# A change to a kernel

A Trainium2 kernel in raw Bass. Each change is traced through the code before it is run; then its result is given, and at the end why.

## The inputs

The reference program's inputs, by name, type and shape:

~~~text
x: float32 [8, 512, 512]
ctx_1024: float32 [8, 77, 512]
mask_SxS2_bk1: bool [512, 77]
mask_BxS2_bf0: bool [8, 77]
L0_attn_W_in: float32 [2048, 512]
L0_attn_W_conv: float32 [1024, 1, 4]
L0_attn_b_conv: float32 [1024]
L0_attn_W_xproj: float32 [64, 1024]
L0_attn_W_dt: float32 [1024, 32]
L0_attn_b_dt: float32 [1024]
L0_attn_A_log: float32 [1024, 16]
L0_attn_D: float32 [1024]
L0_attn_W_out: float32 [512, 1024]
L0_xattn_Wq: float32 [512, 512]
L0_xattn_bq: float32 [512]
L0_xattn_Wk: float32 [512, 512]
L0_xattn_bk: float32 [512]
L0_xattn_Wv: float32 [512, 512]
L0_xattn_bv: float32 [512]
L0_xattn_Wo: float32 [512, 512]
L0_xattn_bo: float32 [512]
L0_ffn_W_r: float32 [512, 512]
L0_ffn_W_k: float32 [512, 512]
L0_ffn_W_v: float32 [512, 512]
L0_ffn_mu_r: float32 [512]
L0_ffn_mu_k: float32 [512]
~~~

## The kernel

This version passes the check below. Parts that the changes do not touch are left out, as marked.

~~~python
import concourse.bass as bass
from concourse import mybir
from contextlib import ExitStack
FP32 = mybir.dt.float32
U8 = mybir.dt.uint8
ALU = mybir.AluOpType
ACT = mybir.ActivationFunctionType
AX = mybir.AxisListType
P = 128
EPS = 1e-5
def mamba_pass(nc, shared, ident, xres, mv, x, x_t, c_dram, w_u, w_res, w_conv, b_conv, w_x, w_dt, a_log, d_skip, w_out, ident_d, x1,
               ctx_t, wk, wv, bk, wq, k_dram, v_dram):
    NB, T, DM = x.shape
    DI = w_u.shape[2]
    NS = a_log.shape[2]
    KT = DM // P
    ND = DI // P
    TT = T // P
    TAPS = w_conv.shape[2]
    TP = TAPS - 1
    DTR = 32
    B0, C0 = DTR + 1, P // 2 + DTR + 1
    NU = NS // 2
    NC = NU // 2
    H = P // 2
    NG = NB * ND
    TOTAL = NG * NU
    AHEAD = 3
    BY_DVE, BY_ACT = (0, 3), (1, 2, 4, 5, 6, 7)
    DECAYS = ((3,), (4,), (5,), (6,), (7,), (), (8, 9), (10,))
    EARLY = 4
    FIRST_U = (0, 2, 4, 5, 6)
    TWO_U = (0, 1, 4)
    MOST = (5, 5, 6, 6)
    NR = 12
    MERGES = 3
    SUMS = (6, 7)
    NSUM = len(SUMS)
    BANK_A, BANK_B = 6, 7
    LAST = NB - 1
    NK = ctx_t.shape[2] // NB
    CTX_PARTS = ((0, 3 * NK), (3 * NK, 6 * NK), (6 * NK, NB * NK))
    V_SLOTS = ((0, 5), (1, 1), (1, 5), (2, 1), (3, 1), (4, 1), (4, 5), (5, 1))
    ctx = ExitStack()
    with ctx:
        def sb(name, shape, dt=FP32):
            return ctx.enter_context(nc.sbuf_tensor("mamba_" + name, shape, dt))
        def sem(name):
            return ctx.enter_context(nc.semaphore(name))
# ... lines 50 to 60 left out
        eps, tick, ones, rstd = small[:, 0:1], small[:, 1:2], small[:, 2:3], small[:, 4:4 + TT]
# ... lines 62 to 74 left out
        ps = ctx.enter_context(nc.psum_tensor("ps", [P, 8, T], FP32))
# ... lines 76 to 130 left out
        v_proj, v_taken = sem("v_proj"), sem("v_taken")
# ... lines 132 to 138 left out
        def ctx_part(i):
            n0, n1 = CTX_PARTS[i]
            return wx[:].rearrange("p d q -> p (d q)")[:, 0:KT * (n1 - n0)].rearrange("p (k n) -> p k n", k=KT)
        def k_rest(j):
            w = 2 * NK
            return vst[j // 3][:, (j % 3) * w:(j % 3 + 1) * w]
# ... lines 145 to 147 left out
        def wu_tile(n):
            if 2 <= n < ND:
                r, half = NR - 4 + n // 2 - 1, n % 2
                return ring[:, r, half, :].rearrange("p (k q) -> p k q", k=KT)
            return wu[n % 2]
        def in_blocks(row):
            return row.rearrange("p (i b t) -> p i b t", i=2, b=TT)
        def y_bank(g):
            return 4 + g % 2
        def o1_bank(tb):
            return BANK_A if tb in (1, 2) else BANK_B
        def dt_bank(b, d):
            return d if b == 0 and d < 2 else 4 + d % 2
# ... lines 161 to 163 left out
            def load_wu(n):
                sp.wait_ge(u_proj, n - ND + 1 if n < ND + 2 else n - 1)
                j = n % ND
                sp.dma_start(wu[n % 2][:], w_u[:, :, j * P:(j + 1) * P]).then_inc(wu_loaded[n % 2], 16)
            def load_first_wu(j):
                sp.dma_start(wu_tile(j)[:], w_u[:, :, j * P:(j + 1) * P]).then_inc(wu_first[j], 16)
            def load_wres(g):
                if g >= 2:
                    sp.wait_ge(r_proj, g - 1)
                sp.dma_start(wres[g % 2][:], w_res[g % ND]).then_inc(wres_loaded[g % 2], 16)
            def load_xt(b):
                if b >= 2:
                    sp.wait_ge(r_proj, (b - 1) * ND)
                sp.dma_start(xt[b % 2][:], x_t[b]).then_inc(xt_loaded[b % 2], 16)
            def store_c(b):
                sp.wait_ge(xdbl_ready, b + 1)
                if b >= 1:
                    for p in range(NC):
                        sp.wait_ge(c_loaded[p], 16 * b)
                sp.dma_start(c_dram, xdbl[C0:C0 + NS, :]).then_inc(c_stored, 16)
            def load_c(b, p):
                if b >= 1:
                    sp.wait_ge(c_done, (b * ND - 1) * NU + 2 * p + 2)
                if p == 0:
                    sp.wait_ge(c_stored, 16 * (b + 1))
                sp.dma_start(c_row[:, 4 * p:4 * p + 4, :],
                             c_dram[4 * p:4 * p + 4, :].unsqueeze(0).broadcast_to([P, 4, T])
                             ).then_inc(c_loaded[p], 16)
            def load_ctx(i):
                if i == 0:
                    sp.wait_ge(x_proj, NB)
                else:
                    sp.wait_ge(v_proj, 3 * i)
                n0, n1 = CTX_PARTS[i]
                sp.dma_start(ctx_part(i), ctx_t[:, :, n0:n1]).then_inc(ctx_loaded[i], 16)
            def load_wv():
                sp.wait_ge(r_proj, LAST * ND)
                sp.dma_start(wv_s[:], wv).then_inc(wv_loaded, 16)
                sp.wait_ge(tap_last, NG)
                sp.dma_start(bcv[:, 0:KT], bk).then_inc(bk_loaded, 16)
            def load_wk():
                sp.wait_ge(o2_proj, LAST * TT)
                sp.dma_start(wk_s, wk).then_inc(wk_loaded, 16)
                sp.dma_start(ctx_u[:, :, 0:6 * NK], ctx_t[:, :, 0:6 * NK]).then_inc(wk_loaded, 16)
            def store_v(i):
                sp.wait_ge(v_taken, i + 1)
                sp.dma_start(v_dram[i], vst[i % 2][0:NK, :]).then_inc(v_stored[i % 2], 16)
            def store_k():
                for j in range(KT):
                    sp.wait_ge(k_taken, j + 1)
                    sp.dma_start(k_dram[:, j, 0:6 * NK], kst[:, j, 0:6 * NK]).then_inc(k_stored, 16)
                for j in range(KT):
                    sp.wait_ge(k_taken, KT + j + 1)
                    sp.dma_start(k_dram[:, j, 6 * NK:], k_rest(j)).then_inc(k_stored, 16)
            def load_next():
                sp.wait_ge(dbu_ready, TOTAL)
                nq = KT * DM
                sp.dma_start(shared[:, 0:nq], wq.rearrange("p k q -> p (k q)")).then_inc(next_loaded, 16)
                sp.wait_ge(stored, 16 * TT)
                for tb in range(TT):
                    sp.dma_start(shared[:, nq + tb * DM:nq + (tb + 1) * DM], x1[0, tb * P:(tb + 1) * P, :]
                                 ).then_inc(next_loaded, 16)
            def store(b, tb):
                sp.wait_ge(normed, b * TT + tb + 1)
                sp.dma_start(x1[b, tb * P:(tb + 1) * P, :], xres[:, tb, :]).then_inc(stored, 16)
            def load_x(b):
                if b >= 1:
                    sp.wait_ge(stored, 16 * TT * b)
                for tb in range(TT):
                    sp.dma_start(xres[:, tb, :], x[b, tb * P:(tb + 1) * P, :]).then_inc(x_loaded, 16)
# ... lines 234 to 336 left out
            def b_columns(b):
                pe.wait_ge(xdbl_ready, b + 1)
                for tb in range(TT):
                    for i in range(2):
                        t0 = (i * TT + tb) * H
                        m = nc.tensor.matmul(ps[i * H:(i + 1) * H, BANK_A, tb * P:tb * P + NS], xdbl[:, t0:t0 + H],
                                             ident[:, B0:B0 + NS], start=True, stop=True, tile_position=(0, i * H))
                m.then_inc(bt_proj, 1)
# ... lines 345 to 429 left out
            def y_transposes(g):
                pe.wait_ge(yt_ready, g + 1)
                pe.wait_ge(du_ready, g + 1)
                for tb in range(TT):
                    m = nc.tensor.matmul(ps[:, y_bank(g), tb * P:(tb + 1) * P], y_t[:, tb * P:(tb + 1) * P], ident[:],
                                         is_transpose=True, start=False, stop=(tb == TT - 1), skip_group_check=True)
                m.then_inc(y_back, 1)
# ... lines 437 to 457 left out
            def out_second(b, tb, bank, ds):
                for d in ds:
                    pe.wait_ge(yg_ready, b * ND + d + 1)
                    m = nc.tensor.matmul(ps[:, bank, :], u[b % 2][:, d, tb * P:(tb + 1) * P], wout[:, d, :],
                                         start=(d == MOST[tb]), stop=(d == ND - 1))
                if ds[-1] == ND - 1:
                    m.then_inc(o2_proj, 1)
# ... lines 465 to 479 left out
            def k_context(j, bank):
                if j == 0:
                    pe.wait_ge(v_taken, NB)
                    pe.wait_ge(wk_loaded, 32)
                for kt in range(KT):
                    m = nc.tensor.matmul(ps[:, bank, 0:6 * NK], wk_s[:, kt, j * P:(j + 1) * P], ctx_u[:, kt, 0:6 * NK],
                                         start=(kt == 0), stop=(kt == KT - 1))
                m.then_inc(k_proj, 1)
            def k_context_rest(j, bank, n0):
                for kt in range(KT):
                    m = nc.tensor.matmul(ps[:, bank, n0:n0 + 2 * NK], wk_s[:, kt, j * P:(j + 1) * P],
                                         ctx_part(2)[:, kt, :], start=(kt == 0), stop=(kt == KT - 1))
                m.then_inc(k_proj, 1)
# ... lines 493 to 602 left out
            def exp_tables():
                nc.scalar.preload_act_table_set("natural_log_exp_and_others")
# ... lines 605 to 616 left out
            def silu_u(n):
                b, j = n // ND, n % ND
                act.wait_ge(taps, TP * (n + 1))
                nc.scalar.activation(u[b % 2][:, j, :], u[b % 2][:, j, :], ACT.Silu).then_inc(u_ready, 1)
            def take_xdbl(b):
                act.wait_ge(x_proj, b + 1)
                if b >= 1:
                    act.wait_ge(c_stored, 16 * b)
                nc.scalar.activation(xdbl[:], ps[:, BANK_A, :], ACT.Identity,
                                     bias=ones[:]).then_inc(xdbl_ready, 1)
            def softplus(b, d):
                act.wait_ge(dt_proj, b * ND + d + 1)
                nc.scalar.activation(delta[:, d % EARLY, :], ps[:, dt_bank(b, d), :], ACT.Softplus).then_inc(delta_ready, 1)
            def take_vt(g):
                act.wait_ge(vt_proj, g + 1)
                nc.scalar.copy(v_t[g % 2][:], ps[:, y_bank(g - 1), :]).then_inc(vt_ready, 1)
# ... lines 633 to 647 left out
            def take_res(g):
                act.wait_ge(r_proj, g + 1)
                if g >= 2:
                    act.wait_ge(yg_ready, g - 1)
                nc.scalar.activation(gate[g % 2][:], ps[:, BANK_B, :], ACT.Silu).then_inc(r_taken, 1)
            def scale_skip(g):
                b, d = g // ND, g % ND
                act.wait_ge(yt_ready, g + 1)
                nc.scalar.activation(ps[:, y_bank(g), :], u[b % 2][:, d, :], ACT.Copy,
                                     scale=dsk[:, d:d + 1]).then_inc(du_ready, 1)
            def take_yt(g):
                act.wait_ge(summed, (g + 1) * NSUM)
                if g >= 1:
                    act.wait_ge(y_back, g)
                nc.scalar.copy(y_t[:], ps[:, y_bank(g), :]).then_inc(yt_ready, 1)
# ... lines 663 to 744 left out
            def take_v(i):
                act.wait_ge(v_proj, i + 1)
                if i >= 2:
                    act.wait_ge(v_stored[i % 2], 16 * (i // 2))
                nc.scalar.copy(vst[i % 2][0:NK, :], ps[0:NK, BANK_A, :]).then_inc(v_taken, 1)
            def take_k(j, bank):
                act.wait_ge(k_proj, j + 1)
                nc.scalar.activation(kst[:, j, 0:6 * NK], ps[:, bank, 0:6 * NK], ACT.Identity,
                                     bias=bcv[:, j:j + 1]).then_inc(k_taken, 1)
            def take_k_rest(j, bank, n0):
                act.wait_ge(k_proj, KT + j + 1)
                nc.scalar.activation(k_rest(j), ps[:, bank, n0:n0 + 2 * NK], ACT.Identity,
                                     bias=bcv[:, j:j + 1]).then_inc(k_taken, 1)
            def norm(b, tb):
                act.wait_ge(shifted, b * TT + tb + 1)
                nc.scalar.activation(xres[:, tb, :], xres[:, tb, :], ACT.Identity, bias=mv[:, tb, 1:2],
                                     scale=rstd[:, tb:tb + 1]).then_inc(normed, 1)
# ... lines 762 to 803 left out
            def take_bcol(b):
                dve.wait_ge(bt_proj, b + 1)
                if b >= 2:
                    dve.wait_ge(diag_act, len(BY_ACT) * (b - 1))
                nc.vector.tensor_copy(b_col[:], ps[:, BANK_A, :].rearrange("p (a c) -> p a c", a=TT)[:, :, 0:NS]
                                      ).then_inc(bcol_ready, 1)
            def make_diag(b, k):
                dve.wait_ge(bcol_ready, b + 1)
                if b >= 1:
                    dve.wait_ge(dbu_ready, (b * ND - 1) * NU + k + 1)
                nc.vector.tensor_tensor(diag_b[:, :, k], eye2[:].unsqueeze(1).unsqueeze(3).broadcast_to([P, TT, H, 2]),
                                        b_col[:, :, 2 * k:2 * k + 2].unsqueeze(2).broadcast_to([P, TT, H, 2]),
                                        ALU.mult).then_inc(diag_ready, 1)
# ... lines 817 to 826 left out
            def gate_y(g):
                b, d = g // ND, g % ND
                dve.wait_ge(r_taken, g + 1)
                dve.wait_ge(y_back, g + 1)
                nc.vector.tensor_tensor(u[b % 2][:, d, :], ps[:, y_bank(g), :], gate[g % 2][:],
                                        ALU.mult).then_inc(yg_ready, 1)
            def add_first(b, tb):
                if tb == 0:
                    dve.wait_ge(x_loaded, 16 * TT * (b + 1))
                dve.wait_ge(o1_proj, b * TT + tb + 1)
                nc.vector.tensor_tensor(xres[:, tb, :], ps[:, o1_bank(tb), :], xres[:, tb, :],
                                        ALU.add).then_inc(z1_done, 1)
# ... lines 839 to 914 left out
        def _(pool):
            def make_v(g):
                b, d = g // ND, g % ND
                pool.wait_ge(delta_ready, g + 1)
                pool.wait_ge(u_ready, g + 1)
                if g >= 1:
                    pool.wait_ge(vt_proj, g)
                nc.gpsimd.tensor_tensor(v[:].rearrange("p b i t -> p i b t"), in_blocks(delta[:, d % EARLY, :]),
                                        in_blocks(u[b % 2][:, d, :]), ALU.mult).then_inc(v_ready, 1)
            def times_c(q):
                g, k = q // NU, q % NU
                if g % ND == 0 and k % 2 == 0:
                    pool.wait_ge(c_loaded[k // 2], 16 * (g // ND + 1))
                pool.wait_ge(scanned, q + 1)
                nc.gpsimd.tensor_tensor(ring[:, q % NR], ring[:, q % NR], c_row[:, 2 * k:2 * k + 2, :],
                                        ALU.mult).then_inc(c_done, 1)
            def merge(g, p):
                src, dst = (g * NU + 2 * p) % NR, (g * NU + 2 * p + 2) % NR
                pool.wait_ge(c_done, g * NU + 2 * p + 4)
                if p >= 1:
                    pool.wait_ge(merged[p - 1], 16 * (g + 1))
                nc.gpsimd.dma_start(ring[:, dst:dst + 2], ring[:, src:src + 2], accum_op=ALU.add).then_inc(merged[p], 16)
            pool.wait_ge(wx_loaded, 16)
            nc.gpsimd.tensor_copy(wx[:, :, C0:C0 + NS], wx[:, :, B0 + NS:B0 + 2 * NS]).then_inc(wx_spread, 1)
            pool.wait_ge(wx_spread, 1)
            nc.gpsimd.tensor_copy(wx[:, :, H:H + DTR + 1], wx[:, :, 0:DTR + 1]).then_inc(wx_spread, 1)
            pool.wait_ge(consts, 5)
            make_v(0)
            for g in range(NG):
                for k in range(NU):
                    if k == 0 and g + 1 < NG:
                        make_v(g + 1)
                    times_c(g * NU + k)
                    if k == 1 and g >= 1:
                        merge(g - 1, 2)
                    if k in (3, 6):
                        merge(g, k // 4)
            merge(NG - 1, 2)
def cross_attention_ffn_pass(nc, shared, ident, xres, mv_last, x1, k_dram, v_dram, attn_mask, pad_mask, wo, bq, bv, bo,
                             wr, wkf, wvf, mu_r, mu_k, out):
    NB, T, DM = x1.shape
    NK = v_dram.shape[1]
    KT = DM // P
    TT = T // P
    DK = 32
    NH = DM // DK
    HB = P // DK
    HW = HB * NK
    SCALE = 1.0 / DK ** 0.5
    MASKED = -3e38
    LIVE = -1e38
    FRONT, FFN, ATTEND = 2 * KT, 3 * KT, NH + KT
    ROW_A = FRONT + FFN + ATTEND
    ROW_V = TT * KT + TT + TT
    def front_a(b):
        return 0 if b == 0 else FRONT if b == 1 else b * ROW_A - FFN
    def q_a(b, j):
        if b == 1:
            return front_a(1) + KT + j + (ATTEND if j >= 2 else 0)
        return front_a(b) + KT + j + (KT if b > 0 and j >= 2 else 0)
    def x2_a(b):
        return LAST_A if b == NB - 1 else ROW_A - FFN + FRONT if b == 0 else front_a(b + 1) + KT + 2
    def ffn_a(b):
        return LAST_A if b == NB - 1 else (b + 1) * ROW_A - FFN + FRONT
    def attend_a(b):
        return b * ROW_A + FRONT + (KT + 2 if b == 0 else 0)
    def scores_v(b):
        return 0 if b == 0 else b * ROW_V - TT
    def out_v(b):
        return b * ROW_V + TT * KT
    LAST_A, LAST_V = attend_a(NB - 1) + ATTEND, out_v(NB - 1) + TT
    ctx = ExitStack()
    with ctx:
        def sb(name, shape, dt=FP32):
            return ctx.enter_context(nc.sbuf_tensor("xf_" + name, shape, dt))
        def sem(name):
            return ctx.enter_context(nc.semaphore("xf_" + name))
        def wait_at_least(eng, s, value):
            if not (isinstance(value, int) and value <= 0):
                eng.wait_ge(s, value)
        wo_s, wr_s, wkf_s, wvf_s = (sb(n, [P, KT, DM]) for n in ("wo", "wr", "wkf", "wvf"))
        wq_s = shared[:, 0:KT * DM].rearrange("p (k q) -> p k q", k=KT)
        k_t = sb("k_t", [P, KT, NB * NK])
# ... lines 998 to 1001 left out
        kf = ot = sb("kf", [P, KT, T])
# ... lines 1003 to 1005 left out
        x2t = sb("x2t", [P, KT, T + 1])
        xr, xk = sb("xr", [P, KT, T]), sb("xk", [P, KT, T])
        r_s = sb("r_s", [P, TT, DM])
        bo_s, bv_s = sb("bo_s", [P, DM]), sb("bv_s", [P, DM])
        bq_s, mur, muk, omr, omk = (sb(n, [P, KT]) for n in ("bq", "mur", "muk", "omr", "omk"))
# ... lines 1011 to 1016 left out
        st6, mv, rstd = sb("st6", [P, TT, 6]), sb("mv", [P, TT, 2]), sb("rstd", [P, TT])
        gst6, gmv, grstd = sb("gst6", [P, TT, 6]), sb("gmv", [P, TT, 2]), sb("grstd", [P, TT])
        rstd_last = sb("rstd_last", [P, TT])
        def x_tile(b):
            return xres if b == NB - 1 else xn[b % 3]
        ps = ctx.enter_context(nc.psum_tensor("xf_ps", [P, 8, T], FP32))
        q_loaded = sem("q_loaded")
        k_loaded = sem("k_loaded")
        v_loaded = sem("v_loaded")
        wo_loaded = sem("wo_loaded")
        w_loaded = sem("w_loaded")
        x_loaded = [sem(f"x_loaded{i}") for i in range(3)]
        last_ln, last_rstd, last_normed = sem("last_ln"), sem("last_rstd"), sem("last_normed")
        zeroed = sem("zeroed")
        consts = sem("consts")
        a_filled, a_taken = sem("a_filled"), sem("a_taken")
        v_filled, v_taken = sem("v_filled"), sem("v_taken")
        biased = sem("biased")
        v_here = sem("v_here")
        masked = sem("masked")
        topped = sem("topped")
        centred = sem("centred")
        exped = sem("exped")
        shares = sem("shares")
        probs = sem("probs")
        scaled = sem("scaled")
        mixed = sem("mixed")
        squared = sem("squared")
        z2_stats = sem("z2_stats")
        rstd2_ln, rstd2 = sem("rstd2_ln"), sem("rstd2")
# ... lines 1047 to 1059 left out
        def _(sp):
            def load(b):
                for tb in range(TT):
                    sp.dma_start(xn[b % 3][:, tb, :], x1[b, tb * P:(tb + 1) * P, :]).then_inc(x_loaded[b % 3], 16)
            def store(b):
                for tb in range(TT):
                    sp.wait_ge(normed3, b * TT + tb + 1)
                    sp.dma_start(out[b, tb * P:(tb + 1) * P, :], x_tile(b)[:, tb, :]).then_inc(stored, 16)
            for dst, src in q_loads:
                sp.dma_start(dst, src).then_inc(q_loaded, 16)
            sp.dma_start(k_t[:], k_dram).then_inc(k_loaded, 16)
            for dst, src in v_loads:
                sp.dma_start(dst, src).then_inc(v_loaded, 16)
            sp.dma_start(wo_s[:], wo).then_inc(wo_loaded, 16)
            load(1)
            for dst, src in loads:
                sp.dma_start(dst, src).then_inc(w_loaded, 16)
            load(2)
            for b in range(NB):
                store(b)
                if b + 3 < NB - 1:
                    sp.wait_ge(stored, (b + 1) * (16 * TT))
                    load(b + 3)
            sp.wait_ge(stored, NB * TT * 16)
        @block.tensor
        def _(pe):
            def a_bank(a):
                wait_at_least(pe, a_taken, a - 4)
            def v_bank(v):
                wait_at_least(pe, v_taken, v - 4)
            def product_a(a, i, lhs_t, rhs):
                a_bank(a + (i + 1))
                for kt in range(KT):
                    m = nc.tensor.matmul(ps[:, (a + i) % 4, :], lhs_t(kt), rhs(kt), start=(kt == 0),
                                         stop=(kt == KT - 1))
                m.then_inc(a_filled, 1)
            def product_v(v, i, lhs_t, rhs):
                v_bank(v + (i + 1))
                for kt in range(KT):
                    m = nc.tensor.matmul(ps[:, 4 + i % 4, :], lhs_t(kt), rhs(kt), start=(kt == 0), stop=(kt == KT - 1))
                m.then_inc(v_filled, 1)
            def transposed(a, i, source):
                a_bank(a + (i + 1))
                for tb in range(TT):
                    m = nc.tensor.transpose(ps[:, (a + i) % 4, tb * P:(tb + 1) * P], source[:, tb, i * P:(i + 1) * P],
                                            ident[:])
                m.then_inc(a_filled, 1)
            def x1_transposes(b):
                if b == NB - 1:
                    pe.wait_ge(last_normed, TT)
                elif b > 0:
                    pe.wait_ge(x_loaded[b % 3], (b // 3 + (b % 3 > 0)) * (16 * TT))
                for kt in range(KT):
                    transposed(front_a(b), kt, x_tile(b))
            def q_product(b, j):
                if j == 0:
                    pe.wait_ge(a_taken, front_a(b) + KT)
                product_a(q_a(b, j), 0, lambda kt: wq_s[:, kt, j * P:(j + 1) * P], lambda kt: x1t[:, kt, :])
            def x2_transposes(b):
                pe.wait_ge(normed2, b * TT + TT)
                for kt in range(KT):
                    transposed(x2_a(b), kt, x_tile(b))
            def scores(b, tb):
                v = scores_v(b)
                if tb == 0:
                    pe.wait_ge(a_taken, q_a(b, KT - 1) + 1)
                for j in range(KT):
                    for i in range(HB):
# ... lines 1128 to 1134 left out
                        if j == KT - 1:
                            m.then_inc(v_filled, 1)
            def ffn_k(b, a, j):
                a_bank(a + (KT + j + 1))
                for kt in range(KT):
                    if j == 0:
                        pe.wait_ge(mixed, b * (2 * KT) + kt + 1)
                    m = nc.tensor.matmul(ps[:, (a + j) % 4, :], wkf_s[:, kt, j * P:(j + 1) * P], xk[:, kt, :],
                                         start=(kt == 0), stop=(kt == KT - 1))
                m.then_inc(a_filled, 1)
            def ffn_r(a, tb):
                product_a(a, 2 * KT + tb, lambda kt: xr[:, kt, tb * P:(tb + 1) * P], lambda kt: wr_s[:, kt, :])
            def ffn_v(b, v):
                pe.wait_ge(squared, b * KT + KT)
                for tb in range(TT):
                    product_v(v, tb, lambda kt: kf[:, kt, tb * P:(tb + 1) * P], lambda kt: wvf_s[:, kt, :])
            def last_out(a, v):
                def x2_columns(tb):
                    pe.wait_ge(normed2, (NB - 1) * TT + tb + 1)
                    for kt in range(KT):
                        a_bank(LAST_A + (kt + 1))
                        m = nc.tensor.transpose(ps[:, (LAST_A + kt) % 4, tb * P:(tb + 1) * P],
                                                x_tile(NB - 1)[:, tb, kt * P:(kt + 1) * P], ident[:])
                        if tb == TT - 1:
                            m.then_inc(a_filled, 1)
                for tb in range(TT):
                    v_bank(v + (tb + 1))
                    for kt in range(KT):
                        if tb == 0 and kt >= KT - 2:
                            pe.wait_ge(a_taken, a + ATTEND + kt - (KT - 1))
                        m = nc.tensor.matmul(ps[:, 4 + tb, :], ot[:, kt, tb * P:(tb + 1) * P], wo_s[:, kt, :],
                                             start=(kt == 0), stop=(kt == KT - 1))
                    m.then_inc(v_filled, 1)
                    if tb >= 2:
                        x2_columns(tb - 2)
                for tb in (TT - 2, TT - 1):
                    x2_columns(tb)
            def attend(b):
                a, v = attend_a(b), out_v(b)
                n = 0
                def values(j, n):
                    pe.wait_ge(a_taken, a + ends[j])
                    a_bank(a + (n + 1))
                    for i in range(HB):
                        h = j * HB + i
                        m = nc.tensor.matmul(ps[i * DK:(i + 1) * DK, (a + n) % 4, :], v_cur[0:NK, h * DK:(h + 1) * DK],
                                             pt[0:NK, h % (2 * HB), :], start=True, stop=True,
                                             tile_position=(0, i * DK))
                    m.then_inc(a_filled, 1)
                if b == 0:
                    pe.wait_ge(wo_loaded, 16)
                pe.wait_ge(probs, b * TT + TT)
                pe.wait_ge(v_here, b + 1)
                ends = []
                for j in range(KT):
                    for i in range(HB):
                        h = j * HB + i
                        a_bank(a + (n + 1))
                        for tb in range(TT):
                            m = nc.tensor.transpose(ps[0:NK, (a + n) % 4, tb * P:(tb + 1) * P], pr[:, tb, h, :], ident[:])
                        m.then_inc(a_filled, 1)
                        n += 1
                    ends.append(n)
                    if j >= 1:
                        values(j - 1, n)
                        n += 1
                values(KT - 1, n)
                if 0 < b < NB - 1:
                    x1_transposes(b + 1)
                if b == NB - 1:
                    last_out(a, v)
                    return
                for kts, ready in ((range(KT - 1), ATTEND - 1), (range(KT - 1, KT), ATTEND)):
                    pe.wait_ge(a_taken, a + ready)
                    for tb in range(TT):
                        if kts[0] == 0:
                            v_bank(v + (tb + 1))
                        for kt in kts:
                            m = nc.tensor.matmul(ps[:, 4 + tb, :], ot[:, kt, tb * P:(tb + 1) * P], wo_s[:, kt, :],
                                                 start=(kt == 0), stop=(kt == KT - 1))
                        if kts[-1] == KT - 1:
                            m.then_inc(v_filled, 1)
            def row(b):
                if b != 1:
                    q_product(b, 0)
                    q_product(b, 1)
                if b > 1:
                    x2_transposes(b - 1)
                q_product(b, 2)
                q_product(b, 3)
                if b == 1:
                    x2_transposes(0)
                if b > 0:
                    a = ffn_a(b - 1)
                    for tb in range(TT - 1):
                        ffn_k(b - 1, a, tb)
                        scores(b, tb)
                    ffn_k(b - 1, a, KT - 1)
                    pe.wait_ge(mixed, (b - 1) * (2 * KT) + 2 * KT)
                    ffn_r(a, 0)
                    scores(b, TT - 1)
                    for tb in range(1, TT):
                        ffn_r(a, tb)
                    ffn_v(b - 1, scores_v(b) + TT * KT)
                else:
                    pe.wait_ge(k_loaded, 16)
                    for tb in range(TT):
                        scores(b, tb)
                        if tb == 2:
                            x1_transposes(1)
                    q_product(1, 0)
                    q_product(1, 1)
                    pe.wait_ge(w_loaded, 16 * len(loads))
                attend(b)
            x1_transposes(0)
            for b in range(NB):
                row(b)
            for j in range(KT):
                ffn_k(NB - 1, LAST_A, j)
            pe.wait_ge(mixed, NB * (2 * KT))
            for tb in range(TT):
                ffn_r(LAST_A, tb)
            ffn_v(NB - 1, LAST_V)
        @block.scalar
        def _(act):
            def exp_tables():
                nc.scalar.preload_act_table_set("natural_log_exp_and_others")
            def front_x(b):
                a = front_a(b)
                for kt in range(KT):
                    act.wait_ge(a_filled, a + (kt + 1))
                    nc.scalar.copy(x1t[:, kt, :], ps[:, kt, :]).then_inc(a_taken, 1)
            def take_q(b, j):
                a = q_a(b, j)
                act.wait_ge(a_filled, a + 1)
                nc.scalar.activation(qt[:, j, :], ps[:, a % 4, :], ACT.Identity,
                                     bias=bq_s[:, j:j + 1]).then_inc(a_taken, 1)
            def rstd_of(stats, n, var, dst, ln_done, done, b):
                act.wait_ge(stats, b * n + n)
                nc.scalar.activation(dst[:], var[:, :, 1], ACT.Ln, bias=eps[:]).then_inc(ln_done, 1)
                act.wait_ge(ln_done, b + 1)
                nc.scalar.activation(dst[:], dst[:], ACT.Exp, scale=-0.5).then_inc(done, 1)
            def take_x2(b):
                a = x2_a(b)
                for kt in range(KT):
                    act.wait_ge(a_filled, a + (kt + 1))
                    nc.scalar.copy(x2t[:, kt, 1:], ps[:, (a + kt) % 4, :]).then_inc(a_taken, 1)
            def scale_x2(b, dst, mu, kts):
                a = x2_a(b)
                for kt in kts:
                    act.wait_ge(a_taken, a + (kt + 1))
                    nc.scalar.activation(dst[:, kt, :], x2t[:, kt, 1:], ACT.Copy,
                                         scale=mu[:, kt:kt + 1]).then_inc(scaled, 1)
            def exp(b, tb):
                act.wait_ge(centred, b * TT + tb + 1)
                nc.scalar.activation(pr[:, tb], pr[:, tb], ACT.Exp).then_inc(exped, 1)
            def take_k(a, j):
                act.wait_ge(a_filled, a + (KT + j + 1))
                nc.scalar.activation(kf[:, j, :], ps[:, j, :], ACT.Relu).then_inc(a_taken, 1)
            def take_r(a, tb):
                act.wait_ge(a_filled, a + (2 * KT + tb + 1))
                nc.scalar.activation(r_s[:, tb, :], ps[:, tb, :], ACT.Sigmoid).then_inc(a_taken, 1)
            def rstd_block(stats, var, dst, ln_done, done, tb):
                act.wait_ge(stats, (NB - 1) * (2 * TT) + 2 * tb + 2)
                nc.scalar.activation(dst[:, tb:tb + 1], var[:, tb, 1:2], ACT.Ln, bias=eps[:]).then_inc(ln_done, 1)
                act.wait_ge(ln_done, NB - 1 + tb + 1)
                nc.scalar.activation(dst[:, tb:tb + 1], dst[:, tb:tb + 1], ACT.Exp, scale=-0.5).then_inc(done, 1)
            def rstd_ffn(b):
                rstd_of(z3_stats, 2 * TT, gmv, grstd, rstd3_ln, rstd3, b)
            def attend(b, before):
                a = attend_a(b)
                n = 0
                def values(j, n):
                    act.wait_ge(a_filled, a + (n + 1))
                    nc.scalar.copy(ot[:, j, :], ps[:, (a + n) % 4, :]).then_inc(a_taken, 1)
                for j in range(KT):
                    for i in range(HB):
                        h = j * HB + i
                        act.wait_ge(a_filled, a + (n + 1))
                        nc.scalar.copy(pt[0:NK, h % (2 * HB), :], ps[0:NK, (a + n) % 4, :]).then_inc(a_taken, 1)
                        n += 1
                    if j == 0 and before:
                        rstd_ffn(b - 1)
                    if j >= 1:
                        values(j - 1, n)
                        n += 1
                values(KT - 1, n)
            def rstd_of_last():
                nc.scalar.activation(rstd_last[:], mv_last[:, :, 1], ACT.Ln, bias=eps[:]).then_inc(last_ln, 1)
                act.wait_ge(last_ln, 1)
                nc.scalar.activation(rstd_last[:], rstd_last[:], ACT.Exp, scale=-0.5).then_inc(last_rstd, 1)
            def row(b):
                if b != 1:
                    front_x(b)
                if b == 0:
                    act.wait_ge(q_loaded, 16 * len(q_loads))
                    act.wait_ge(consts, 5)
                    act.wait_ge(zeroed, 1)
                    rstd_of_last()
                if b > 0:
                    rstd_of(z2_stats, 2 * TT, mv, rstd, rstd2_ln, rstd2, b - 1)
                if b != 1:
                    take_q(b, 0)
                    take_q(b, 1)
                else:
                    take_q(b, 2)
                    take_q(b, 3)
                if b > 0:
                    take_x2(b - 1)
                    scale_x2(b - 1, xk, muk, range(KT))
                if b != 1:
                    take_q(b, 2)
                if b > 0:
                    scale_x2(b - 1, xr, mur, (0, 1))
                if b != 1:
                    take_q(b, 3)
                if b > 0:
                    scale_x2(b - 1, xr, mur, (2, 3))
                for tb in range(TT):
                    exp(b, tb)
                    if b == 0 and tb == 1:
                        front_x(1)
                    if b == 0 and tb >= 2:
                        take_q(1, tb - 2)
                    if b > 0 and tb < 2:
                        take_k(ffn_a(b - 1), 2 * tb)
                        take_k(ffn_a(b - 1), 2 * tb + 1)
                if b > 0:
                    for tb in range(TT):
                        take_r(ffn_a(b - 1), tb)
                    exp_tables()
                attend(b, b > 0)
            exp_tables()
            for b in range(NB):
                row(b)
            for tb in range(TT):
                rstd_block(z2_stats, mv, rstd, rstd2_ln, rstd2, tb)
            take_x2(NB - 1)
            scale_x2(NB - 1, xk, muk, range(KT))
            scale_x2(NB - 1, xr, mur, range(KT))
            for j in range(KT):
                take_k(LAST_A, j)
            for tb in range(TT):
                take_r(LAST_A, tb)
            exp_tables()
            for tb in range(TT):
                rstd_block(z3_stats, gmv, grstd, rstd3_ln, rstd3, tb)
        @block.vector
        def _(dve):
            dve.wait_ge(q_loaded, 16 * len(q_loads))
            nc.vector.tensor_scalar(am[:], am_u[:], MASKED, None, ALU.mult).then_inc(consts, 1)
            nc.vector.tensor_scalar(pm[:], pm_u[:], MASKED, None, ALU.mult).then_inc(consts, 1)
            nc.vector.tensor_scalar(omr[:], mur[:], -1.0, 1.0, ALU.mult, ALU.add).then_inc(consts, 1)
            nc.vector.tensor_scalar(omk[:], muk[:], -1.0, 1.0, ALU.mult, ALU.add).then_inc(consts, 1)
            nc.vector.memset(eps[:], EPS).then_inc(consts, 1)
            dve.wait_ge(consts, 5)
            dve.wait_ge(zeroed, 1)
            def mix(b, which):
                dst, om = ((xk, omk), (xr, omr))[which]
                for kt in range(KT):
                    dve.wait_ge(scaled, b * (2 * KT) + (which * KT + kt + 1))
                    nc.vector.scalar_tensor_tensor(dst[:, kt, :], x2t[:, kt, 0:T], om[:, kt:kt + 1], dst[:, kt, :],
                                                   ALU.mult, ALU.add).then_inc(mixed, 1)
            def shares_of(b, tb):
                n = (b * TT + tb) * 3
                dve.wait_ge(exped, b * TT + tb + 1)
                nc.vector.tensor_reduce(total[:, tb], pr[:, tb], AX.X, ALU.add).then_inc(shares, 1)
                dve.wait_ge(shares, n + 1)
                nc.vector.scalar_tensor_tensor(total[:, tb], top[:, tb], LIVE, total[:, tb], ALU.is_gt,
                                               ALU.mult).then_inc(shares, 1)
                dve.wait_ge(shares, n + 2)
                nc.vector.reciprocal(total[:, tb], total[:, tb]).then_inc(shares, 1)
            def weigh_first(tb):
                dve.wait_ge(shares, tb * 3 + 3)
                nc.vector.tensor_tensor(pr[:, tb], pr[:, tb], total[:, tb].unsqueeze(2).broadcast_to([P, NH, NK]),
                                        ALU.mult).then_inc(probs, 1)
            def softmax(b, first):
                v = scores_v(b)
# ... lines 1413 to 1417 left out
                for tb in range(TT):
                    for i in range(HB):
                        dve.wait_ge(v_filled, v + (tb * HB + i + 1))
                        nc.vector.scalar_tensor_tensor(
                            pr[:, tb].rearrange("p (j i) n -> p i j n", i=HB)[:, i],
                            ps[:, 4 + i, 0:HW].rearrange("p (j n) -> p j n", j=KT), SCALE,
                            mask[:, tb, :].unsqueeze(1).broadcast_to([P, KT, NK]),
                            ALU.mult, ALU.add).then_inc(v_taken, 1)
                    dve.wait_ge(v_taken, v + (tb + 1) * KT)
                    nc.vector.tensor_reduce(top[:, tb], pr[:, tb], AX.X, ALU.max).then_inc(topped, 1)
                    if tb >= 1:
# ... lines 1429 to 1438 left out
            def norms(b, stats_mv, rs, ready, done):
                dve.wait_ge(ready, b + 1)
                for tb in range(TT):
                    nc.vector.tensor_scalar(x_tile(b)[:, tb, :], x_tile(b)[:, tb, :], stats_mv[:, tb, 0:1],
                                            rs[:, tb:tb + 1], ALU.subtract, ALU.mult).then_inc(done, 1)
            def norm_block(stats_mv, rs, ready, done, tb):
                dve.wait_ge(ready, NB - 1 + tb + 1)
                nc.vector.tensor_scalar(x_tile(NB - 1)[:, tb, :], x_tile(NB - 1)[:, tb, :], stats_mv[:, tb, 0:1],
                                        rs[:, tb:tb + 1], ALU.subtract, ALU.mult).then_inc(done, 1)
            def ffn_out(b, a, v):
                dve.wait_ge(a_taken, a + FFN)
                for tb in range(TT):
                    dve.wait_ge(v_filled, v + (tb + 1))
                    nc.vector.tensor_tensor(r_s[:, tb, :], r_s[:, tb, :], ps[:, 4 + tb, :], ALU.mult
                                            ).then_inc(v_taken, 1)
                    dve.wait_ge(v_taken, v + (tb + 1))
                    nc.vector.tensor_tensor(x_tile(b)[:, tb, :], x_tile(b)[:, tb, :], r_s[:, tb, :],
                                            ALU.add).then_inc(z3, 1)
                    dve.wait_ge(z3, b * TT + tb + 1)
                    nc.vector.bn_stats(gst6[:, tb, :], x_tile(b)[:, tb, :]).then_inc(z3_stats, 1)
                    dve.wait_ge(z3_stats, b * (2 * TT) + 2 * tb + 1)
                    nc.vector.tensor_copy(tick[:], eps[:])
                    nc.vector.bn_aggr(gmv[:, tb, :], gst6[:, tb, :]).then_inc(z3_stats, 1)
                    if b == NB - 1 and tb >= 1:
                        norm_block(gmv, grstd, rstd3, normed3, tb - 1)
                if b == NB - 1:
                    norm_block(gmv, grstd, rstd3, normed3, TT - 1)
            def attention_out(b):
                v = out_v(b)
                for tb in range(TT):
                    dve.wait_ge(v_filled, v + (tb + 1))
                    if tb == 0:
                        dve.wait_ge(biased, b * TT + TT)
                    nc.vector.tensor_tensor(x_tile(b)[:, tb, :], x_tile(b)[:, tb, :], ps[:, 4 + tb, :],
                                            ALU.add).then_inc(v_taken, 1)
                    dve.wait_ge(v_taken, v + (tb + 1))
                    nc.vector.bn_stats(st6[:, tb, :], x_tile(b)[:, tb, :]).then_inc(z2_stats, 1)
                    dve.wait_ge(z2_stats, b * (2 * TT) + 2 * tb + 1)
                    nc.vector.tensor_copy(tick[:], eps[:])
                    nc.vector.bn_aggr(mv[:, tb, :], st6[:, tb, :]).then_inc(z2_stats, 1)
                    if b == NB - 1 and tb >= 1:
                        norm_block(mv, rstd, rstd2, normed2, tb - 1)
                if b == NB - 1:
                    norm_block(mv, rstd, rstd2, normed2, TT - 1)
            def norms_of_last():
                dve.wait_ge(last_rstd, 1)
                for tb in range(TT):
                    nc.vector.tensor_scalar(xres[:, tb, :], xres[:, tb, :], mv_last[:, tb, 0:1], rstd_last[:, tb:tb + 1],
                                            ALU.subtract, ALU.mult).then_inc(last_normed, 1)
            def row(b):
                if b > 0:
                    norms(b - 1, mv, rstd, rstd2, normed2)
                softmax(b, b == 0)
                if b == 2:
                    norms_of_last()
                if b > 0:
                    ffn_out(b - 1, ffn_a(b - 1), scores_v(b) + TT * KT)
                    norms(b - 1, gmv, grstd, rstd3, normed3)
                attention_out(b)
            for b in range(NB):
                row(b)
            mix(NB - 1, 0)
            mix(NB - 1, 1)
            ffn_out(NB - 1, LAST_A, LAST_V)
        @block.gpsimd
        def _(pool):
            nc.gpsimd.memset(x2t[:, :, 0:1], 0.0).then_inc(zeroed, 1)
            pool.wait_ge(v_loaded, 16 * len(v_loads))
            def prepare(b):
                pool.wait_ge(a_filled, attend_a(0) + ATTEND if b == 1 else front_a(b) + KT)
                for tb in range(TT):
                    nc.gpsimd.tensor_tensor(x_tile(b)[:, tb, :], x_tile(b)[:, tb, :], bo_s[:],
                                            ALU.add).then_inc(biased, 1)
                nc.gpsimd.tensor_tensor(v_cur[0:NK, :], v_all[0:NK, b, :], bv_s[0:NK, :], ALU.add).then_inc(v_here, 1)
            def centre(b, tb):
                pool.wait_ge(topped, b * TT + tb + 1)
                nc.gpsimd.tensor_tensor(pr[:, tb], pr[:, tb], top[:, tb].unsqueeze(2).broadcast_to([P, NH, NK]),
                                        ALU.subtract).then_inc(centred, 1)
            def weigh(b, tb):
                pool.wait_ge(shares, (b * TT + tb) * 3 + 3)
                nc.gpsimd.tensor_tensor(pr[:, tb], pr[:, tb], total[:, tb].unsqueeze(2).broadcast_to([P, NH, NK]),
                                        ALU.mult).then_inc(probs, 1)
            def squares(b, js):
                for j in js:
                    pool.wait_ge(a_taken, ffn_a(b) + (KT + j + 1))
                    nc.gpsimd.tensor_tensor(kf[:, j, :], kf[:, j, :], kf[:, j, :], ALU.mult).then_inc(squared, 1)
            for b in range(NB):
                prepare(b)
                centre(b, 0)
                centre(b, 1)
                weigh(b, 0)
                if b > 0:
                    squares(b - 1, (0, 1))
                centre(b, 2)
                weigh(b, 1)
                centre(b, 3)
                if b > 0:
                    squares(b - 1, (2, 3))
                    weigh(b, 2)
                    weigh(b, 3)
            squares(NB - 1, range(KT))
def decoder_layer(nc, t, out):
    x = t["x"]
    ns = t["a_log"].shape[2]
    c_dram = nc.dram_tensor("c_rows", (ns, x.shape[1]), FP32).ap()
    x1 = nc.dram_tensor("x1", x.shape, FP32).ap()
    nb, nk, dm = x.shape[0], t["pad_mask"].shape[1], x.shape[2]
    k_dram = nc.dram_tensor("k_heads", (P, dm // P, nb * nk), FP32).ap()
    v_dram = nc.dram_tensor("v_heads", (nb, nk, dm), FP32).ap()
    ctx = ExitStack()
    with ctx:
        shared = ctx.enter_context(nc.sbuf_tensor("shared", [P, x.shape[1] // P * ns * (P // 2)], FP32))
        ident = ctx.enter_context(nc.sbuf_tensor("ident_both", [P, P], FP32))
        xres = ctx.enter_context(nc.sbuf_tensor("x_rows", [P, x.shape[1] // P, dm], FP32))
        mv = ctx.enter_context(nc.sbuf_tensor("x_stats", [P, x.shape[1] // P, 2], FP32))
# ... lines 1554 to 1558 left out
def kernel(**inputs):
# ... lines 1560 to 1563 left out
    def blocks(w, p=P):
        return np.ascontiguousarray(w.reshape(w.shape[0] // p, p, -1).transpose(1, 0, 2))
# ... lines 1566 to 1601 left out
    t = {n: nc.dram_tensor(n, v.shape, mybir.dt.from_np(v.dtype), kind="ExternalInput").ap()
         for n, v in arrays.items()}
    out = nc.dram_tensor("out", a["x"].shape, FP32, kind="ExternalOutput").ap()
# ... lines 1605 to 1608 left out
~~~

## The check

Each version is built for the chip and then run in the instruction-level simulator with its race detector on. The run must end, and the outputs must be finite and agree with the reference within bounds. A version can fail by a data race, a semaphore race, a deadlock, NaN or inf, wrong values, a read of memory that it has not written, or a refusal by the build. The simulator fills memory that was never written with NaN and refuses most reads of bytes that still belong to an earlier tile.

## Change 1, to the kernel above

~~~diff
--- before.py
+++ after.py
@@ -982,6 +982,9 @@
         return 0 if b == 0 else b * ROW_V - TT
     def out_v(b):
         return b * ROW_V + TT * KT
+    HALF, PAIRS = T // 2, KT // 2
+    def half_of(h):
+        return slice(h * HALF, (h + 1) * HALF)
     LAST_A, LAST_V = attend_a(NB - 1) + ATTEND, out_v(NB - 1) + TT
     ctx = ExitStack()
     with ctx:
@@ -1027,6 +1030,7 @@
         w_loaded = sem("w_loaded")
         x_loaded = [sem(f"x_loaded{i}") for i in range(3)]
         last_ln, last_rstd, last_normed = sem("last_ln"), sem("last_rstd"), sem("last_normed")
+        half_scaled, half_mixed = sem("half_scaled"), sem("half_mixed")
         zeroed = sem("zeroed")
         consts = sem("consts")
         a_filled, a_taken = sem("a_filled"), sem("a_taken")
@@ -1148,14 +1152,32 @@
                 pe.wait_ge(squared, b * KT + KT)
                 for tb in range(TT):
                     product_v(v, tb, lambda kt: kf[:, kt, tb * P:(tb + 1) * P], lambda kt: wvf_s[:, kt, :])
+            def last_k(j, h):
+                t0 = j % 2 * HALF
+                for kt in range(KT):
+                    if j == 0:
+                        pe.wait_ge(half_mixed, h * KT + kt + 1)
+                    m = nc.tensor.matmul(ps[:, 4 + h * PAIRS + j // 2, t0:t0 + HALF], wkf_s[:, kt, j * P:(j + 1) * P],
+                                         xk[:, kt, half_of(h)], start=(kt == 0), stop=(kt == KT - 1))
+                if j % 2 == 1:
+                    m.then_inc(a_filled, 1)
+            def last_r(tb):
+                if tb == 0:
+                    pe.wait_ge(a_taken, LAST_A + KT)
+                for kt in range(KT):
+                    m = nc.tensor.matmul(ps[:, tb, :], xr[:, kt, tb * P:(tb + 1) * P], wr_s[:, kt, :], start=(kt == 0),
+                                         stop=(kt == KT - 1))
+                m.then_inc(a_filled, 1)
             def last_out(a, v):
                 def x2_columns(tb):
                     pe.wait_ge(normed2, (NB - 1) * TT + tb + 1)
                     for kt in range(KT):
-                        a_bank(LAST_A + (kt + 1))
-                        m = nc.tensor.transpose(ps[:, (LAST_A + kt) % 4, tb * P:(tb + 1) * P],
+                        i = tb // 2 * PAIRS + kt // 2
+                        a_bank(LAST_A + (i + 1))
+                        t0 = kt % 2 * HALF + tb % 2 * P
+                        m = nc.tensor.transpose(ps[:, (LAST_A + i) % 4, t0:t0 + P],
                                                 x_tile(NB - 1)[:, tb, kt * P:(kt + 1) * P], ident[:])
-                        if tb == TT - 1:
+                        if tb % 2 == 1 and kt % 2 == 1:
                             m.then_inc(a_filled, 1)
                 for tb in range(TT):
                     v_bank(v + (tb + 1))
@@ -1167,8 +1189,15 @@
                     m.then_inc(v_filled, 1)
                     if tb >= 2:
                         x2_columns(tb - 2)
-                for tb in (TT - 2, TT - 1):
-                    x2_columns(tb)
+                x2_columns(TT - 2)
+                pe.wait_ge(v_taken, LAST_V - PAIRS)
+                for j in range(KT):
+                    last_k(j, 0)
+                    if j == 1:
+                        x2_columns(TT - 1)
+                pe.wait_ge(v_taken, LAST_V)
+                for j in range(KT):
+                    last_k(j, 1)
             def attend(b):
                 a, v = attend_a(b), out_v(b)
                 n = 0
@@ -1249,11 +1278,9 @@
             x1_transposes(0)
             for b in range(NB):
                 row(b)
-            for j in range(KT):
-                ffn_k(NB - 1, LAST_A, j)
-            pe.wait_ge(mixed, NB * (2 * KT))
+            pe.wait_ge(mixed, (NB - 1) * (2 * KT) + KT)
             for tb in range(TT):
-                ffn_r(LAST_A, tb)
+                last_r(tb)
             ffn_v(NB - 1, LAST_V)
         @block.scalar
         def _(act):
@@ -1367,13 +1394,32 @@
             exp_tables()
             for b in range(NB):
                 row(b)
-            for tb in range(TT):
+            def last_x2(h):
+                for i in range(PAIRS):
+                    n = LAST_A + h * PAIRS + i
+                    act.wait_ge(a_filled, n + 1)
+                    nc.scalar.copy(x2t[:, 2 * i:2 * i + 2, 1 + h * HALF:1 + (h + 1) * HALF],
+                                   ps[:, n % 4, :].rearrange("p (k t) -> p k t", k=2)).then_inc(a_taken, 1)
+                for kt in range(KT):
+                    act.wait_ge(a_taken, LAST_A + h * PAIRS + kt // 2 + 1)
+                    nc.scalar.activation(xk[:, kt, half_of(h)], x2t[:, kt, 1 + h * HALF:1 + (h + 1) * HALF], ACT.Copy,
+                                         scale=muk[:, kt:kt + 1]).then_inc(half_scaled, 1)
+            def last_k(h):
+                for i in range(PAIRS):
+                    act.wait_ge(a_filled, LAST_A + KT + h * PAIRS + i + 1)
+                    nc.scalar.activation(kf[:, 2 * i:2 * i + 2, half_of(h)],
+                                         ps[:, 4 + h * PAIRS + i, :].rearrange("p (k t) -> p k t", k=2), ACT.Relu
+                                         ).then_inc(a_taken, 1)
+            for tb in range(TT - 1):
                 rstd_block(z2_stats, mv, rstd, rstd2_ln, rstd2, tb)
-            take_x2(NB - 1)
-            scale_x2(NB - 1, xk, muk, range(KT))
-            scale_x2(NB - 1, xr, mur, range(KT))
-            for j in range(KT):
-                take_k(LAST_A, j)
+            last_x2(0)
+            rstd_block(z2_stats, mv, rstd, rstd2_ln, rstd2, TT - 1)
+            last_x2(1)
+            for kt in range(KT):
+                nc.scalar.activation(xr[:, kt, :], x2t[:, kt, 1:], ACT.Copy,
+                                     scale=mur[:, kt:kt + 1]).then_inc(scaled, 1)
+            last_k(0)
+            last_k(1)
             for tb in range(TT):
                 take_r(LAST_A, tb)
             exp_tables()
@@ -1394,6 +1440,16 @@
                 for kt in range(KT):
                     dve.wait_ge(scaled, b * (2 * KT) + (which * KT + kt + 1))
                     nc.vector.scalar_tensor_tensor(dst[:, kt, :], x2t[:, kt, 0:T], om[:, kt:kt + 1], dst[:, kt, :],
+                                                   ALU.mult, ALU.add).then_inc(mixed, 1)
+            def mix_half(h):
+                for kt in range(KT):
+                    dve.wait_ge(half_scaled, h * KT + kt + 1)
+                    nc.vector.scalar_tensor_tensor(xk[:, kt, half_of(h)], x2t[:, kt, half_of(h)], omk[:, kt:kt + 1],
+                                                   xk[:, kt, half_of(h)], ALU.mult, ALU.add).then_inc(half_mixed, 1)
+            def mix_last_r():
+                for kt in range(KT):
+                    dve.wait_ge(scaled, (NB - 1) * (2 * KT) + kt + 1)
+                    nc.vector.scalar_tensor_tensor(xr[:, kt, :], x2t[:, kt, 0:T], omr[:, kt:kt + 1], xr[:, kt, :],
                                                    ALU.mult, ALU.add).then_inc(mixed, 1)
             def shares_of(b, tb):
                 n = (b * TT + tb) * 3
@@ -1479,7 +1535,9 @@
                     if b == NB - 1 and tb >= 1:
                         norm_block(mv, rstd, rstd2, normed2, tb - 1)
                 if b == NB - 1:
+                    mix_half(0)
                     norm_block(mv, rstd, rstd2, normed2, TT - 1)
+                    mix_half(1)
             def norms_of_last():
                 dve.wait_ge(last_rstd, 1)
                 for tb in range(TT):
@@ -1497,8 +1555,7 @@
                 attention_out(b)
             for b in range(NB):
                 row(b)
-            mix(NB - 1, 0)
-            mix(NB - 1, 1)
+            mix_last_r()
             ffn_out(NB - 1, LAST_A, LAST_V)
         @block.gpsimd
         def _(pool):
@@ -1520,7 +1577,7 @@
                                         ALU.mult).then_inc(probs, 1)
             def squares(b, js):
                 for j in js:
-                    pool.wait_ge(a_taken, ffn_a(b) + (KT + j + 1))
+                    pool.wait_ge(a_taken, ffn_a(b) + KT + (j + 1 if b < NB - 1 else PAIRS + j // 2 + 1))
                     nc.gpsimd.tensor_tensor(kf[:, j, :], kf[:, j, :], kf[:, j, :], ALU.mult).then_inc(squared, 1)
             for b in range(NB):
                 prepare(b)
~~~

### Trace

1. The diff in order.
- Helpers: `HALF` = T/2, `PAIRS` = KT/2, `half_of`.
- Semaphores `half_scaled`, `half_mixed`.
- PE: new `last_k`, `last_r`; `x2_columns` packs two kt blocks per bank, banks 0-3; `last_out` now also issues `last_k`, banks 4-7; the tail uses `last_r`.
- ACT: `last_x2`, `last_k`; the tail is reordered around `rstd_block(..., TT - 1)`.
- DVE: `mix_half`, `mix_last_r`; both `mix(NB - 1, ...)` calls are removed.
- Pool: a new `a_taken` threshold in `squares`.

2. Sizes. One PSUM bank holds 512 fp32, so T = 512, TT = 4, HALF = 256. `V_SLOTS` has eight entries and the context parts run 0-3, 3-6, 6-NB, with `k_rest` of width 2*NK, so NB = 8. `KT` is 4 (`q_product(b, 0..3)`, `ps[:, kt, :]`), so PAIRS = 2, NH = 16, FRONT = 8, FFN = 12, ATTEND = 20, ROW_A = 40. LAST_A = 280 + 8 + 20 = 308, and 308 % 4 = 0.

3. `x2_columns`: `i = tb // 2 * PAIRS + kt // 2`, `t0 = kt % 2 * HALF + tb % 2 * P`. For tb=0: kt=0 goes to bank 0 at column 0, kt=1 to bank 0 at 256, kt=2 and 3 to bank 1. For tb=1: columns 128 and 384 of the same banks, with increments at kt=1 and kt=3. For tb=2 and 3: banks 2 and 3, with increments only in tb=3. All columns are covered, and the fills are four. `a_bank(LAST_A + i + 1)` asks at most `a_taken` >= 308, so the banks are free of attention reads.

4. Banks 4-7 in PE `last_k`. Half 0 writes 4 and 5 after `pe.wait_ge(v_taken, LAST_V - PAIRS)`, the DVE having read out blocks 0 and 1. Half 1 writes 6 and 7 after `LAST_V`. Does the second `start=True` in a bank hurt the first group? The Trainium skill's PSUM page says such a start clears the bank's written bits, not its data; the even j group is already complete and its columns are disjoint. Its result stays.

5. `a_filled` in PE program order, as all its increments come from that engine:
- `x2_columns(0)`: none.
- `x2_columns(1)`: LAST_A+1 (bank 0), +2 (bank 1).
- `x2_columns(2)`: none.
- `last_k(0, 0)`: none. `last_k(1, 0)`: `if j % 2 == 1: m.then_inc(a_filled, 1)` gives +3.
- `if j == 1: x2_columns(TT - 1)`: +4 (bank 2), +5 (bank 3).
- `last_k(3, 0)`: +6.
- `last_k(1, 1)`, `last_k(3, 1)`: +7, +8.

6. Do the consumers expect that order? ACT `last_x2(0)` waits +1 and +2: right. ACT `last_x2(1)`, i=0, has n = LAST_A + 2, waits `act.wait_ge(a_filled, n + 1)`, which is +3, and copies `ps[:, 2, :]`. But +3 is the increment of `last_k(1, 0)`, which comes before the tb=3 transposes into bank 2. For i=1 the wait is +4, which is bank 2's completion, yet the copy reads bank 3, completed at +5.

7. Might another wait close it? Before `last_x2(1)` ACT runs `rstd_block(..., TT - 1)`, which produces `rstd2`. That only enables DVE's `norm_block(..., TT - 1)`, whose `normed2` increment PE awaits in `x2_columns(3)`. Nothing returns from that transpose to ACT except `a_filled`. After the Exp, ACT waits only for +3. PE reaches +3 through `half_mixed` 1..4 from `mix_half(0)`, without needing the norm of block 3. So the ACT copy of bank 2 is not ordered after the transposes into columns 128-255 and 384-511. PE in turn has no wait on that copy: `a_bank(LAST_A + 3)` asks only `a_taken` >= LAST_A-1. The write and the read are unordered both ways, in one bank. The PSUM page also names a collision for two engines in one bank and quadrant. Blocks of tb=2 are in place by PE order, so only tb=3's are exposed.

8. Does the ACT `last_k` also slip? `last_k(0)` waits +5 and +6: pair 0 was complete at +3 and pair 1 at +6. `last_k(1)` waits +7 and +8, matching. `take_r` waits +9 to +12, and `last_r` supplies these. The misfit is confined to `last_x2(1)`.

9. Cycles of waiting. DVE `mix_half(0)` needs `half_scaled` 1..4 from `last_x2(0)`, which needs `normed2` of blocks 0 and 1; those norms precede it. ACT's Ln for block 3 needs `z2_stats`, issued before `mix_half(0)`. `mix_half(1)` follows `norm_block` 3. No cycle, and thresholds are reachable.

10. `x2t` and `xk`. `mix_half(0)` reads x2t columns 0-255; column 0 is zeroed, 1-256 come from `last_x2(0)`, and the ACT scale waits `a_taken` before signalling. `mix_half(1)` reads 256-511. The xr scale comes after all four `a_taken` waits. These are ordered.

11. `kf` is the same memory as `ot`. ACT writes `kf` after +5, issued after the `ot` products on PE, so the overwrite is safe. `squares` for b=7 waits LAST_A + 7, 7, 8, 8, matching the pair copies (half 1 of pair j//2). `ffn_v` waits for all `squared`, so banks 4-7 have been read. `last_r` waits LAST_A+4, so banks 0-3 have been copied. `mixed` 60 and `scaled` 57..60 are met by four increments each.

12. Left out: the body of `softmax` and part of `scores`, which do not bear on steps 5 to 7. Weighing: the one fault is step 6, and it holds on every schedule because PE's program order puts the `last_k` increment before the tb=3 transposes. Stale values could follow, but the unordered PSUM access is what the detector should meet first. The forecast is a data race on PSUM bank 2 between the ACT copy in `last_x2(1)` and PE's `x2_columns(3)`, with bank 3 next.

Verdict before the run: it fails with a data race (chance of passing: 4 in 100).

### Result

The version failed with a data race.

~~~text
PsumBankConflict: PSUM bank conflict (core 0): Activation READ(xf_ps) and the earlier PE WRITE(xf_ps) both use PSUM bank 2, partitions 0-31, and nothing orders them: the earlier instruction is PE instruction #8726 and engine Activation is only synchronized with PE instructions through #8724.
Prior Instruction I-20329 :  PE Matmult wait:S[xf_a_taken]>=307 out=[dt.float32@xf_ps_set+1408:[[4096, 128], [1, 128]]] in=[dt.float32@ident_both_set:[[128, 128], [1, 128]], dt.float32@x_rows_set+1664:[[2048, 128], [1, 128]]] start_tensor_calc=True stop_tensor_calc=True is_transpose=True tile_size=(128, 128) tile_position=(0, 0)  update:S[xf_a_filled]++1
Current Instruction I-21295 : ACT TensorCopy wait:S[xf_a_filled]>=311 out=[dt.float32@xf_x2t_set+257:[[2052, 128], [513, 2], [1, 256]]] in=[dt.float32@xf_ps_set+1024:[[4096, 128], [1, 512]]]  update:S[xf_a_taken]++1
~~~

## Trying a fix

Step 6 found it. Current `wait:S[xf_a_filled]>=311` is LAST_A+3, raised by `last_k(1, 0)` at PE #8724. Prior #8726, at +1408 in bank 2 (block 3, kt=1), raises 312. Issuing `x2_columns(TT - 1)` before `last_k(1, 0)` restores the counts for both banks 2 and 3.

~~~diff
--- before.py
+++ after.py
@@ -1194,5 +1194,5 @@
                 for j in range(KT):
                     last_k(j, 0)
-                    if j == 1:
+                    if j == 0:
                         x2_columns(TT - 1)
                 pe.wait_ge(v_taken, LAST_V)
~~~

Now +3 and +4 complete banks 2 and 3, and +5 and +6 complete banks 4 and 5, exactly as `last_x2(1)` and `last_k(0)` count them. No cycle opens: the norm of block 3 needs `mix_half(0)`, which depends on blocks 0 and 1 only, and `last_k(0, 0)` raises no `a_filled`. A second fault hidden in the rearranged tail or in left-out lines is the remaining risk, and a small one. Chance of passing: 91 in 100.

The patched version passed the check.

The run confirms that the patched order removes the conflict on bank 2 and that nothing hidden behind it fails this check; it was not run on a chip. The patch cures the fault, though `last_k(1, 0)` now waits behind block 3's norm, an overlap given up. Raising ACT's wait by one for h = 1 would keep it. "blocks 0 and 1 only" holds of data: ACT's `last_x2(0)` also follows `rstd_block` for block 2.

## Why change 1 failed

A wait for a count covers an event only if that event's increment, or one sure to come after the event, is sure to be among those counted. An increment that comes earlier than its own wait assumes is still covered by that wait, as pair 0 in step 8 shows. Before the change every `x2_columns` came before the first `ffn_k` of the last batch, so the counts matched. A run on a chip could go wrong too: the Trainium skill's PSUM page says that two engines in one bank and quadrant at the same time raise an error and that colliding reads mostly get wrong data.

The trace in hindsight. The forecast of the change was right. Steps 5 and 6 decided it, and step 7 ruled out another wait that could close the gap; these hold. The message agrees with the sizes inferred in step 2. The second pair of step 6, on bank 3, follows from the same code and was not reported by the run; the patched version removes it too. Step 12 set aside the left-out `softmax` and `scores`, and nothing in the results needs them.

To carry over. When new work that raises a shared counting semaphore is interleaved between increments that waits count, list the increments in the producer's program order and check that the event each wait needs is raised at or before its threshold.
